# A change to a kernel

A Trainium2 kernel in raw Bass. Each change is traced through the code before it is run; then its result is given, and at the end why.

## The inputs

From the reference program:

~~~python
kernel_name = 'mk_audio_tower_d1_tok_audfeat4096_r4_b67b80'
~~~

The reference program's inputs, by name, type and shape:

~~~text
x: float32 [32, 256, 256]
L0_tok_W_proj: float32 [1024, 1024]
L0_tok_b_proj: float32 [1024]
L0_tok_ln_g: float32 [1024]
L0_tok_ln_b: float32 [1024]
L0_tok_W_wgen: float32 [1024, 40]
L0_tok_b_wgen: float32 [40]
L0_tok_W_ff: float32 [1024, 1024]
L0_tok_b_ff: float32 [1024]
L0_attn_w_qkv: float32 [1536, 1024]
L0_attn_b_qkv: float32 [1536]
L0_attn_w_o: float32 [1024, 512]
L0_attn_b_o: float32 [1024]
L0_ffn_up: float32 [16, 64, 256]
L0_ffn_down: float32 [16, 256, 64]
L0_ffn_perm: int32 [1024]
~~~

## The kernel

This version passes the check below. Parts that the changes do not touch are left out, as marked.

~~~python
import concourse.bass as bass
from concourse import mybir
from contextlib import ExitStack
BATCH, FRAMES, CHANNELS, STRIDE = 32, 256, 256, 4
SEQ = FRAMES // STRIDE
D = CHANNELS * STRIDE
TOKENS = BATCH * SEQ
P = 128
KB = D // P
N = 512
CH = TOKENS // N
TILES = N // P
TAPS, CONV_HEADS = 5, 8
LOGITS = TAPS * CONV_HEADS
# ... lines 15 to 17 left out
FF_HEADS, FF_IN, FF_MID = 16, 64, 256
FFB = 2 * FF_MID // P
# ... lines 20 to 25 left out
UNITS = TILES * CONV_HEADS
def audio_tower(nc, x_t, w_proj, w_ff, w_gen, w_qkv_t, w_o_t, up, down, vecs, perm, *outs):
# ... lines 28 to 33 left out
    stat_s = nc.dram_tensor("stat_s", [2 * CH, 2, N], F32, kind="Internal").ap()
    band_s = nc.dram_tensor("band_s", [UNITS * BAND], F32, kind="Internal").ap()
    ctx = ExitStack()
    with ctx:
        base = (nc.sbuf_base + 63) // 64 * 64
        def place(name, shape, dt, at):
            return nc.alloc_sbuf_tensor_at(name, shape, dt, offset=base + at)
        def sem(name):
            return ctx.enter_context(nc.semaphore(name))
        KIB = 1024
        R1, R2, CONST = 0, 64 * KIB, 128 * KIB
        STAGE = CONST + 7 * KIB
        LNT = STAGE + 8 * KIB
        E = LNT + 10 * KIB
# ... lines 48 to 65 left out
        stage = place("stage", [P, 4, N], F32, STAGE)
# ... lines 67 to 110 left out
        xc_l = place("xc_l", [P, KB, N], F32R, E + 16 * KIB)
        qk = place("qk", [P, 2, N], F32, E + 32 * KIB)
        pr = place("pr", [P, 2, N], F32, E + 40 * KIB)
        pt = place("pt", [P, 2, N], F32, E + 44 * KIB)
        vo = place("vo", [P, N], F32, E + 52 * KIB)
        wo_h = place("wo_h", [P, PAIRS, D], F32R, R2)
        wo_l = place("wo_l", [P, PAIRS, D], F32R, R2 + 16 * KIB)
        vs_h = place("vs_h", [P, PAIRS, N], F32R, R1)
        vs_l = place("vs_l", [P, PAIRS, N], F32R, R1 + 8 * KIB)
        vs = place("vs", [P, PAIRS, N], F32, E + 16 * KIB)
        vs0 = place("vs0", [P, PAIRS, N], F32, LNT)
# ... lines 122 to 129 stand in the diff
        hg = place("hg", [P, 2 * KB, N], F32, R2 + 16 * KIB)
# ... lines 131 to 138 stand in the diff
        masks_ok = sem("masks_ok")
        stage_ld = [sem(f"stage_ld{i}") for i in range(4)]
        w_hi = sem("w_hi")
        w_lo_v = sem("w_lo_v")
        w_lo_g = sem("w_lo_g")
        wg_ok = sem("wg_ok")
        zero_ok, band_zeroed = sem("zero_ok"), sem("band_zeroed")
        a_ld = [sem(f"a_ld{k}") for k in range(KB)]
        a_hi, a_lo, a_used, a_mm, a_ev = (sem(s) for s in ("a_hi", "a_lo", "a_used", "a_mm", "a_ev"))
        a_st = [sem(f"a_st{g}") for g in range(2)]
        ln_pool, ln_mean, ln_d, ln_sq, ln_var, ln_std, ln_rstd = (
            sem(s) for s in ("ln_pool", "ln_mean", "ln_d", "ln_sq", "ln_var", "ln_std", "ln_rstd"))
        st_copied, mean_st, rstd_st = sem("st_copied"), sem("mean_st"), sem("rstd_st")
        b_ld, y_cent = sem("b_ld"), sem("y_cent")
        y_scaled, y_b, yr_hi, yr_lo, yr_used, lg_ev, lgt_mm = (
            sem(s) for s in ("y_scaled", "y_b", "yr_hi", "yr_lo", "yr_used", "lg_ev", "lgt_mm"))
        sm5, exp5, skewed = (sem(s) for s in ("sm5", "exp5", "skewed"))
        band_ld = [sem(f"band_ld{i}") for i in range(2)]
        yt_mm, at_mm, yt_ev, ar_ev = (
            sem(s) for s in ("yt_mm", "at_mm", "yt_ev", "ar_ev"))
        cv_mm, cv_hi, cv_lo, ff_mm, ff_ev, ff_add = (
            sem(s) for s in ("cv_mm", "cv_hi", "cv_lo", "ff_mm", "ff_ev", "ff_add"))
        res_ld = [sem(f"res_ld{i}") for i in range(2)]
        fo_st = [sem(f"fo_st{i}") for i in range(4)]
        c_ld, xc_sc, xc_hi, xc_lo, xc_used = (sem(s) for s in ("c_ld", "xc_sc", "xc_hi", "xc_lo", "xc_used"))
        v_mm, v_ev, qk_mm, q_ev, k_ev = (
            sem(s) for s in ("v_mm", "v_ev", "qk_mm", "q_ev", "k_ev"))
        s_mm, s_masked, s_max, s_sub, s_exp, s_sum, s_rec, s_norm = (
            sem(s) for s in ("s_mm", "s_masked", "s_max", "s_sub", "s_exp", "s_sum", "s_rec", "s_norm"))
        pt_mm, pt0_ev, pt1_ev, pv_mm, vo_ev, vo_st = (
            sem(s) for s in ("pt_mm", "pt0_ev", "pt1_ev", "pv_mm", "vo_ev", "vo_st"))
        vs_ld, vs_hi, vs_lo, vs_used, o_mm, o_ev = (
# ... lines 171 to 180 stand in the diff
                    e.wait_ge(s, c * per + k)
            else:
                e.wait_ge(s, c * per + k)
        def chunks(e, first, last, body):
            body(first)
            if last - first > 1:
                with e.Fori(first + 1, last) as c:
                    body(c)
# ... lines 189 to 193 left out
        def weight_units():
            units = []
# ... lines 196 to 199 left out
            for half in range(2):
                for k in range(KB):
                    cols = slice(half * N, half * N + N)
                    units.append((w_ff[k * P:(k + 1) * P, cols], wf_h[:, k, cols], wf_l[:, k, cols], "g"))
            for k in range(KB):
                units.append((w_qkv_t[k * P:(k + 1) * P, 2 * PART:3 * PART], wv_h[:, k, :], wv_l[:, k, :], "v"))
            for k in range(KB):
                for col, h, l, who in ((0, wq_h, wq_l, "g" if k < 4 else "v"), (1, wk_h, wk_l, "v")):
                    units.append((w_qkv_t[k * P:(k + 1) * P, col * PART:(col + 1) * PART],
                                  h[:, k, :], l[:, k, :], who))
            for half in range(2):
                for k in range(PAIRS):
                    cols = slice(half * N, half * N + N)
# ... lines 213 to 220 stand in the diff
            return units
        units = weight_units()
        U_PROJ, U_FF, U_V, U_QK, U_O, U_DN, U_UP, U_END = 0, 16, 32, 40, 56, 64, 68, 72
        lo_before = [[sum(1 for u in units[:n] if u[3] == who) for n in range(len(units) + 1)] for who in "vg"]
# ... lines 225 to 229 left out
        def unit_load(e, u):
# ... lines 231 to 233 left out
            src = units[u][0]
            if U_DN <= u < U_UP:
                for i in range(4):
                    e.dma_start(stage[:, u % 4, i * P:(i + 1) * P].rearrange("p (b d) -> p b d", b=2),
                                src[:, i]).then_inc(stage_ld[u % 4], 16)
            else:
                dst = stage[:, u % 4, :]
                if u >= U_UP:
                    for i in range(2):
                        for s in range(2):
                            e.dma_start(stage[64 * s:64 * s + 64, u % 4, i * FF_MID:(i + 1) * FF_MID],
                                        up[4 * (u - U_UP) + 2 * i + s]).then_inc(stage_ld[u % 4], 16)
                else:
                    e.dma_start(dst, src).then_inc(stage_ld[u % 4], 16)
        def slot_count(u):
            return sum(16 * (4 if v >= U_DN else 1) for v in range(u % 4, u + 1, 4))
        def unit_views(u):
            st = stage[:, u % 4, :]
            if u < U_DN:
# ... lines 253 to 276 stand in the diff
            pe.matmul(o, wh, xh, start=start, stop=False)
            pe.matmul(o, wh, xl, start=False, stop=False)
            return pe.matmul(o, wl, xh, start=False, stop=stop)
        def ln_sum_pool(g, L, blk):
            g.tensor_tensor(acc[:, :], blk(0), blk(1), ALU.add).then_inc(ln_pool, 1)
            for k in range(2, KB):
                since(g, ln_pool, L, 14, k - 1)
                g.tensor_tensor(acc[:, :], acc[:, :], blk(k), ALU.add).then_inc(ln_pool, 1)
# ... lines 285 to 288 left out
        def ln_center_dve(v, L, k, src, dst):
            if k == 0:
                since(v, ln_mean, L, 1, 1)
            v.tensor_tensor(dst, src, bank[LN_BANK][:, :], ALU.subtract).then_inc(ln_d, 1)
# ... lines 293 to 299 left out
        def ln_var_add(g, L, k):
            since(g, ln_sq, L, 8, k + 1)
            if k > 1:
                since(g, ln_pool, L, 14, 7 + k - 1)
            t = squares(L)
            g.tensor_tensor(vacc[:, :], t[:, 0, :] if k == 1 else vacc[:, :], t[:, k % 2, :],
                            ALU.add).then_inc(ln_pool, 1)
# ... lines 307 to 325 left out
        def stat_copy_act(act, L, S):
            since(act, mean_st, S - 1, 16, 16)
            since(act, ln_d, L - 1, 8, 8)
            since(act, ln_mean, L, 1, 1)
            act.activation(mean_t[:, :], bank[LN_BANK][:, :], ACT.Copy).then_inc(st_copied, 1)
# ... lines 331 to 336 left out
        def stat_square_act(act, L, k):
            since(act, ln_d, L, 8, k + 1)
            act.activation(sq[:, k % 2, :], sq[:, k % 2, :], ACT.Square).then_inc(ln_sq, 1)
        def stat_mean_pe(pe, L):
            since(pe, ln_pool, L, 14, 7)
            pe.matmul(bank[LN_BANK][:, :], mean_w[:, :], acc[:, :], start=True, stop=True).then_inc(ln_mean, 1)
        def stat_var_pe(pe, L, S, b=LN_BANK):
            since(pe, ln_pool, L, 14, 14)
            since(pe, st_copied, S, 1, 1)
            for t in range(TILES):
                tokens = vacc[:, :].rearrange("q (p t) -> q t p", t=TILES)[:, t, :]
                mm = pe.matmul(bank[b][:, t:t + 1], tokens, mean_w[:, 0:1],
                               start=True, stop=True)
            mm.then_inc(ln_var, 1)
        def stat_std_act(act, L, b=LN_BANK):
            since(act, ln_var, L, 1, 1)
            S = L - CH if isinstance(L, int) and L >= 2 * CH else L
            since(act, rstd_st, S - 1, 16, 16)
            act.activation(rstd4[:, :], bank[b][:, 0:TILES], ACT.Sqrt, bias=eps[:, 0:1]).then_inc(ln_std, 1)
        def stat_recip_dve(v, L):
            since(v, ln_std, L, 1, 1)
            v.reciprocal(rstd4[:, :], rstd4[:, :]).then_inc(ln_rstd, 1)
        block = ctx.enter_context(nc.Block())
        @block.sync
        def _(sp):
# ... lines 362 to 388 left out
            def b_load(n):
# ... lines 390 to 399 left out
                dst = db0 if n == 0 else db
# ... lines 401 to 403 left out
            def band_skew(n):
# ... lines 405 to 409 left out
                dst = band_s.rearrange("(u n) -> u n", u=UNITS)[:, 0:P * (P + 1)]
                dst = dst.rearrange("u (t n) -> t u n", t=P)[:, :, 0:TAPS]
                sp.dma_start(dst, wk5[:, :, :]).then_inc(skewed, 16)
            def band_load(n):
# ... lines 414 to 418 left out
                src = band_s.rearrange("(u n) -> u n", u=UNITS)[:, TAPS - 1:TAPS - 1 + P * P]
                src = src.rearrange("u (p n) -> p u n", p=P)
                dst = band0 if n == 0 else band
                for i in range(2):
                    part = slice(i * UNITS // 2, (i + 1) * UNITS // 2)
# ... lines 424 to 506 left out
            for c in range(CH):
# ... lines 508 to 511 left out
                for m in range(PAIRS):
# ... lines 513 to 515 left out
                    if c + 1 == CH and m == 0:
                        for u in range(U_O + 4, U_DN):
                            unit_load(sp, u)
                    if c + 1 == CH and m == 1:
                            h2_load(0)
                            for u in range(U_DN, U_UP):
                                unit_load(sp, u)
            vs_load(1)
            h2_load(1)
            for u in range(U_UP, U_END):
                unit_load(sp, u)
# ... lines 527 to 536 stand in the diff
                if c > 0:
                    stat_store(CH + c - 1, 0)
                for g in range(2):
                    sp.wait_ge(o_ev, 8 * c + 4 * g + 4)
                    sp.dma_start(h2_s[c][g * 4 * P:(g + 1) * 4 * P, :].rearrange("(k p) n -> p k n", p=P),
                                 h2[c % 2][:, 4 * g:4 * g + 4, :]).then_inc(o_st[c % 2][g], 16)
                if c > 0 and c + 1 < CH:
                    h2_load(c + 1)
                if c > 0:
                    stat_store(CH + c - 1, 1)
# ... lines 547 to 557 stand in the diff
                g.memset(t[:, :], value).then_inc(masks_ok, 1)
            g.wait_ge(masks_ok, 7)
            g.affine_select(out=ident[:, :], in_=ident[:, :], compare_op=ALU.not_equal, fill=1.0, base=0,
                            pattern=[[-1, P]], channel_multiplier=1).then_inc(masks_ok, 1)
            for s in range(P // SEQ):
                part = slice(s * SEQ, (s + 1) * SEQ)
                g.wait_ge(masks_ok, 8 + 3 * s)
                g.affine_select(out=valid[part, :], in_=valid[part, :], compare_op=ALU.is_ge, fill=0.0,
                                base=1 - TAPS, pattern=[[1, TAPS]], channel_multiplier=1).then_inc(masks_ok, 1)
                g.wait_ge(masks_ok, 9 + 3 * s)
                g.affine_select(out=maskf[part, part], in_=maskf[part, part], compare_op=ALU.is_gt, fill=0.0,
                                base=0, pattern=[[1, SEQ]], channel_multiplier=-1).then_inc(masks_ok, 1)
                g.wait_ge(masks_ok, 10 + 3 * s)
                g.memset(negs[part, part], MASKED).then_inc(masks_ok, 1)
            g.wait_ge(masks_ok, 14)
            g.tensor_copy(masked[:, :], maskf[:, :]).then_inc(masks_ok, 1)
            for part in range(2):
                g.wait_ge(masks_ok, 15 + part)
                g.affine_select(out=fold[:, :], in_=fold[:, :], compare_op=ALU.not_equal, fill=1.0,
                                base=-part * LOGITS, pattern=[[-1, LOGITS]], channel_multiplier=1).then_inc(masks_ok, 1)
# ... lines 578 to 589 left out
            for k in range(1, KB):
                g.wait_ge(ln_sq, 8 * (CH - 1) + k + 1)
                g.wait_ge(ln_pool, 14 * (CH - 1) + 7 + k - 1)
                g.tensor_tensor(vacc[:, :], d3[:, 0, :] if k == 1 else vacc[:, :], d3[:, k, :],
                                ALU.add).then_inc(ln_pool, 1)
# ... lines 595 to 597 left out
            def b_add(c, m):
                since(g, ff_ev, c, 8, m + 1)
                since(g, res_ld[m % 2], c, 64, 16 * (m // 2 + 1))
                g.tensor_tensor(fo[m % 4][:, :], fo[m % 4][:, :], res[:, m % 2, :], ALU.add).then_inc(ff_add, 1)
# ... lines 602 to 615 left out
            for u in range(U_V, U_O):
                if units[u][3] == "g":
                    unit_lo(g, u)
            with g.Fori(1, CH) as n:
                c_sum(n)
                ln_var_pool(g, n + CH)
                since(g, ln_rstd, n + CH, 1, 1)
                for k in range(KB):
                    g.tensor_tensor(dc[:, k, :], dc[:, k, :], rstd[:, :], ALU.mult).then_inc(xc_sc, 1)
            g.wait_ge(v_mm, 4 * CH)
# ... lines 626 to 634 stand in the diff
                for k in range(1, SUM_SPLIT):
                    g.wait_ge(o_ev, 8 * c + k + 1)
                    stat_sum_pool(g, 2 * CH + c, k, lambda i: h2[c % 2][:, i, :])
            def gather(n, ks=range(KB)):
                for half in range(2):
# ... lines 640 to 688 stand in the diff
            def a_high(c, k):
                since(act, a_ld[k], c, 16, 16)
                released(act, c - 1, k, KB, a_used, a_mm)
                act.activation(xa_h[:, k, :], xs[:, k, :], ACT.Copy).then_inc(a_hi, 1)
# ... lines 693 to 698 left out
            act.activation(wg[:, :, 0, :], wg_raw[:, :, :], ACT.Copy).then_inc(wg_ok, 1)
# ... lines 700 to 724 left out
            def y_base(n, k):
# ... lines 726 to 728 left out
                src, dst = (db0, yb0) if isinstance(n, int) and n == 0 else (db, yb)
                act.activation(dst[:, k, :], src[:, k, :], ACT.Identity,
                               bias=vec[:, LN_B + k:LN_B + k + 1]).then_inc(y_b, 1)
            def y_high(n, k):
                since(act, yr_used, n, 8, k - 1)
                src = db0 if isinstance(n, int) and n == 0 else db
# ... lines 735 to 804 left out
            def b_step(c, ahead):
                first = isinstance(c, int) and c == 0
# ... lines 807 to 868 left out
            def vs_high(c, ks):
                for k in ks:
                    since(act, vs_ld, c, 16, 16)
                    released(act, c - 1, k, PAIRS, vs_used, o_mm)
                    src = vs0 if c == 0 else vs
                    act.activation(vs_h[:, k, :], src[:, k, :], ACT.Copy).then_inc(vs_hi, 1)
# ... lines 875 to 878 left out
            def c_step(c, ahead):
# ... lines 880 to 906 left out
                if not ahead:
                    for u in range(U_O + 4, U_DN):
                        unit_hi(act, u)
                c_pt(c, 2, PT_BANK if ahead else PT_LAST[0])
                c_softmax_exp(c, 3)
                if ahead:
# ... lines 913 to 919 stand in the diff
                if not ahead:
                    c_vals(c, 3)
            chunks(act, 0, CH - 1, lambda c: c_step(c, True))
            c_step(CH - 1, False)
            def xd_high(n, k):
                since(act, xd_sc, n, 8, k + 1)
                since(act, up_mm, n - 1, 32, 4 * k + 4)
                act.activation(xd_h[:, k, :], dd[:, k, :], ACT.Copy).then_inc(xd_hi, 1)
            for c in range(CH):
                if c > 0:
                    L = 2 * CH + c - 1
# ... lines 931 to 937 left out
                else:
                    for half in range(2):
                        act.wait_ge(o_st[0][half], 16 * (CH // 2))
                    xd_high(0, 0)
                    xd_high(0, 1)
                if c > 0:
                    stat_std_act(act, L, VAR_BANK)
                if c + 1 < CH:
                    vs_high(c + 1, [PAIRS - 1])
                if c == 1:
                    for u in range(U_UP, U_END):
# ... lines 949 to 977 stand in the diff
                since(v, a_hi, c, 8, k + 1)
                v.tensor_tensor(xa_l[:, k, :], xs[:, k, :], xa_h[:, k, :].bitcast(F32),
                                ALU.subtract).then_inc(a_lo, 1)
            for k in range(KB):
# ... lines 982 to 986 left out
            v.tensor_tensor(wg[:, :, 1, :], wg_raw[:, :, :], wg[:, :, 0, :].bitcast(F32), ALU.subtract).then_inc(wg_ok, 1)
# ... lines 988 to 997 left out
            def y_center(n, k):
# ... lines 999 to 1001 left out
                v.tensor_tensor(t[:, k, :], t[:, k, :], mt[:, :], ALU.subtract).then_inc(y_cent, 1)
            def y_scale(n, k):
                since(v, y_cent, n, 8, k + 1)
                t = db0 if isinstance(n, int) and n == 0 else db
                v.scalar_tensor_tensor(out=t[:, k, :], in0=t[:, k, :], scalar=vec[:, LN_G + k:LN_G + k + 1],
                                       in1=rt[:, :], op0=ALU.mult, op1=ALU.mult).then_inc(y_scaled, 1)
# ... lines 1008 to 1012 left out
            def y_low(n, k):
                since(v, y_b, n, 8, k + 1)
                since(v, yr_hi, n, 8, k + 1)
                src = yb0 if isinstance(n, int) and n == 0 else yb
                v.tensor_tensor(yr_l[:, k % 2, :], src[:, k, :], yr_h[:, k % 2, :].bitcast(F32),
                                ALU.subtract).then_inc(yr_lo, 1)
            def gates(n):
                since(v, lgt_mm, n, 1, 1)
                since(v, skewed, n - 1, 16, 16)
                per = [P, UNITS, TAPS]
# ... lines 1023 to 1106 left out
            def c_softmax_in(c, m):
                for j in range(2):
                    i = 2 * m + j + 1
                    S = bank[4 + j]
# ... lines 1111 to 1148 left out
            def o_low(c, ks):
                for k in ks:
                    since(v, vs_hi, c, 4, k + 1)
                    src = vs0 if c == 0 else vs
# ... lines 1153 to 1185 left out
            def o_evac(c, ms):
                for m in ms:
                    v.wait_ge(o_ld[c % 2][m // 4], 16 * (c // 2 + 1))
                    v.wait_ge(o_mm, 8 * c + m + 1)
                    v.scalar_tensor_tensor(out=h2[c % 2][:, m, :], in0=bank[m][:, :],
                                           scalar=vec[:, B_O + m:B_O + m + 1], in1=h2[c % 2][:, m, :],
                                           op0=ALU.add, op1=ALU.add).then_inc(o_ev, 1)
            def o_sum(c):
                for m in range(SUM_SPLIT, KB):
                    v.wait_ge(o_ev, 8 * c + m + 1)
                    v.wait_ge(ln_pool, 14 * (2 * CH + c) + m - 1)
                    v.tensor_tensor(acc[:, :], acc[:, :], h2[c % 2][:, m, :], ALU.add).then_inc(ln_pool, 1)
            def o_center(c, ks):
                for k in ks:
# ... lines 1200 to 1226 stand in the diff
                if c > 0:
                    o_center(c - 1, range(4))
                o_evac(c, A_GROUPS[0])
                for k in range(4, KB) if c > 0 else ():
                    o_center(c - 1, [k])
                    if c == CH - 1:
                        d_prep(0, [k - 4])
# ... lines 1234 to 1236 left out
                if c == CH - 1:
                    xd_low(0, 0)
                    xd_low(0, 1)
                o_evac(c, A_GROUPS[2])
                if c + 1 < CH:
                    o_low(c + 1, [PAIRS - 1])
                o_sum(c)
# ... lines 1244 to 1284 stand in the diff
            def a_group(c, g, k):
                ms = A_GROUPS[g]
                if k == 0:
                    since(pe, a_ev, c - 1, 8, ms[-1] + 1)
                    if g == 2 and isinstance(c, int) and c == CH - 1:
                        pe.wait_ge(st_copied, c)
                    elif g == 2:
# ... lines 1292 to 1296 left out
                for m in ms:
                    cols = slice(m * P, (m + 1) * P)
                    mm = split3(pe, bank[m][:, :], (wp_h[:, k, cols], wp_l[:, k, cols]),
                                (xa_h[:, k, :], xa_l[:, k, :]), k == 0, k == KB - 1)
                    if k == KB - 1:
                        mm.then_inc(a_mm, 1)
                if g == 2 and k < KB - 1:
                    mm.then_inc(a_used, 1)
# ... lines 1305 to 1320 left out
            def gate_block(n, k):
# ... lines 1322 to 1327 left out
                for whole in (True, False) if k == 0 else (False, True):
                    if whole:
                        mm = pe.matmul(bank[7][0:2 * LOGITS, :], wg[:, k, :, :], yr_h[:, k % 2, :],
                                       start=k == 0, stop=k == KB - 1)
                    else:
                        mm = pe.matmul(bank[7][0:LOGITS, :], wg[:, k, 0, :], yr_l[:, k % 2, :],
                                       start=False, stop=False)
                mm.then_inc(yr_used, 1)
            def gate_turn(n):
                for t in range(TILES):
                    mm = pe.matmul(bank[gate_turn_bank(n)][:, t * LOGITS:(t + 1) * LOGITS],
                                   lg[:, t * P:(t + 1) * P], fold[0:2 * LOGITS, :], start=True, stop=True)
                mm.then_inc(lgt_mm, 1)
            def turn(n, h):
                first = isinstance(n, int) and n == 0
# ... lines 1343 to 1353 left out
                for t in range(TILES):
                    mm = pe.transpose(bank[YT_BANK + h % 2][:, t * P:(t + 1) * P], y[:, h, t * P:(t + 1) * P],
# ... lines 1356 to 1361 left out
                for t in range(TILES):
                    mm = pe.transpose(bank[AT_BANK + h % 2][:, t * P:(t + 1) * P], b[:, h * TILES + t, :],
                                      ident[:, :])
                mm.then_inc(at_mm, 1)
            def conv(n, h):
# ... lines 1367 to 1372 left out
                for t in range(TILES):
                    cols = slice(t * P, (t + 1) * P)
                    mm = pe.matmul(bank[CV_BANK + h % 2][:, cols], yt[:, h % 2, cols], ar[:, h % 2, cols],
                                   start=True, stop=True)
                mm.then_inc(cv_mm, 1)
            def ff_group(c, g, k):
# ... lines 1379 to 1383 left out
                for m in ms:
                    cols = slice(m * P, (m + 1) * P)
                    mm = split3(pe, bank[m][:, :], (wf_h[:, k, cols], wf_l[:, k, cols]),
# ... lines 1387 to 1389 left out
            def b_step(c, ahead):
                first = isinstance(c, int) and c == 0
# ... lines 1392 to 1450 left out
            def c_values(c, ts, beside=None):
# ... lines 1452 to 1459 left out
                for k in range(KB):
# ... lines 1461 to 1465 left out
                    for t in ts:
                        cols = slice(t * P, (t + 1) * P)
                        mm = split3(pe, bank[t][:, :], (xc_h[:, k, cols], xc_l[:, k, cols]),
# ... lines 1469 to 1471 left out
            def c_qk(c, m, beside=None):
                first = isinstance(c, int) and c == 0
# ... lines 1474 to 1479 left out
                for k in range(KB):
# ... lines 1481 to 1484 left out
                    for i, (wh, wl) in enumerate(((wq_h, wq_l), (wk_h, wk_l))):
                        mm = split3(pe, bank[i][:, :], (wh[:, k, cols], wl[:, k, cols]),
# ... lines 1487 to 1493 left out
            def c_scores(c, m):
# ... lines 1495 to 1498 left out
                for t in range(TILES):
                    cols = slice(t * P, (t + 1) * P)
                    for j, r in enumerate(heads):
                        mm = pe.matmul(bank[4 + j][:, cols], qk[r, 0, cols], qk[r, 1, cols], start=True, stop=True)
                        if t == TILES - 1:
                            mm.then_inc(s_mm, 1)
            def c_turn(c, m, banks=PT_BANK):
                for j in range(2):
# ... lines 1507 to 1510 left out
                    for t in range(TILES):
                        cols = slice(t * P, (t + 1) * P)
                        mm = pe.transpose(bank[banks[j]][:, cols], pr[:, j, cols], ident[:, :])
                    mm.then_inc(pt_mm, 1)
            def c_mix(c, m, js=(0, 1)):
                for j in js:
# ... lines 1517 to 1519 left out
                    for t in range(TILES):
                        cols = slice(t * P, (t + 1) * P)
                        mm = pe.matmul(bank[7][:, cols], vv[:, t, m * P:(m + 1) * P], pt[:, j, cols],
# ... lines 1523 to 1555 left out
            def o_group(c, g, k):
# ... lines 1557 to 1567 left out
                for m in ms:
                    cols = slice(m * P, (m + 1) * P)
                    mm = split3(pe, bank[m][:, :], (wo_h[:, k, cols], wo_l[:, k, cols]),
# ... lines 1571 to 1573 left out
                if g == 2 and k < PAIRS - 1:
                    mm.then_inc(vs_used, 1)
# ... lines 1576 to 1602 left out
            def ff_up(c, a, blk):
                if blk == 0:
                    since(pe, xd_lo, c, 8, a + 1)
                since(pe, gelu_ok, c, 32, 4 * a + 2 * blk - 2)
                cols = slice(blk * P, (blk + 1) * P)
                halves = [slice(FF_IN * j, FF_IN * (j + 1)) for j in range(2)]
                passes = ((up_h, xd_h), (up_h, xd_l), (up_l, xd_h))
                for n, (w, x) in enumerate(passes):
                    for j, r in enumerate(halves):
                        mm = pe.matmul(bank[2 * blk + j][:, :], w[r, a, cols], x[r, a, :],
# ... lines 1613 to 1638 stand in the diff
                if blk == VAR_BANK // 2:
# ... lines 1640 to 1647 stand in the diff
TURN_AFTER = [6, 8]
# ... lines 1649 to 1658 stand in the diff
    return 0 if isinstance(n, int) and n == 0 else 7
def kernel(**inputs):
    import numpy as np
    import concourse.bacc as bacc
# ... lines 1663 to 1682 left out
    for name, v in arrays.items():
        v = np.ascontiguousarray(v)
        given[name] = v
        args.append(nc.dram_tensor(name, v.shape, mybir.dt.from_np(v.dtype), kind="ExternalInput").ap())
    for c in range(CH):
        args.append(nc.dram_tensor(f"out_{c}", (D, N), mybir.dt.float32, kind="ExternalOutput").ap())
# ... lines 1689 to 1692 left out
~~~

## The check

Each version is built for the chip and then run in the instruction-level simulator with its race detector on. The run must end, and the outputs must be finite and agree with the reference within bounds. A version can fail by a data race, a semaphore race, a deadlock, NaN or inf, wrong values, a read of memory that it has not written, or a refusal by the build. The simulator fills memory that was never written with NaN and refuses most reads of bytes that still belong to an earlier tile.

## Change 1, to the kernel above

~~~diff
--- before.py
+++ after.py
@@ -122,8 +122,10 @@
         h2 = [place(f"h2_{i}", [P, KB, N], F32, E + 32 * i * KIB) for i in range(2)]
         up_h = place("up_h", [P, KB, FF_MID], F32R, R1 + 16 * KIB)
         up_l = place("up_l", [P, KB, FF_MID], F32R, R1 + 24 * KIB)
-        dn_h = place("dn_h", [P, KB * FFB, P], F32R, R1 + 32 * KIB)
-        dn_l = place("dn_l", [P, KB * FFB, P], F32R, R1 + 48 * KIB)
+        at = R1 + 32 * KIB
+        dn_h = place("dn_h", [P, KB * 2 * len(SPLIT), P], F32R, at) if SPLIT else None
+        dn_l = place("dn_l", [P, KB * 2 * len(SPLIT), P], F32R, at + 8 * KIB * len(SPLIT)) if SPLIT else None
+        dn_f = place("dn_f", [P, KB * 2 * len(PLAIN), P], F32, at + 16 * KIB * len(SPLIT)) if PLAIN else None
         gt = place("gt", [P, FFB, N], F32, R2)
         g_h = place("g_h", [P, FFB, N], F32R, R2 + 8 * KIB)
         g_l = place("g_l", [P, FFB, N], F32R, R1)
@@ -131,8 +133,8 @@
         dd = place("dd", [P, KB, N], F32, R2 + 48 * KIB)
         xd_h = place("xd_h", [P, KB, N], F32R, E)
         xd_l = place("xd_l", [P, KB, N], F32R, E + 16 * KIB)
-        mtd = place("mtd", [P, N], F32, E + 48 * KIB)
-        rtd = place("rtd", [P, N], F32, E + 50 * KIB)
+        mtd = [place(f"mtd{i}", [P, N], F32, at) for i, at in enumerate((E + 48 * KIB, R1 + 8 * KIB))]
+        rtd = [place(f"rtd{i}", [P, N], F32, at) for i, at in enumerate((E + 50 * KIB, R1 + 10 * KIB))]
         bank = [ctx.enter_context(nc.psum_tensor(f"bank{i}", [P, N], F32)) for i in range(8)]
         LN_BANK = 6
         const_ld = sem("const_ld")
@@ -171,10 +173,12 @@
             sem(s) for s in ("vs_ld", "vs_hi", "vs_lo", "vs_used", "o_mm", "o_ev"))
         o_ld = [[sem(f"o_ld{i}{g}") for g in range(2)] for i in range(2)]
         o_st = [[sem(f"o_st{i}{g}") for g in range(2)] for i in range(2)]
-        d_ld, d_cent = sem("d_ld"), sem("d_cent")
-        g_ld, xd_sc, xd_hi, xd_lo = (sem(s) for s in ("g_ld", "xd_sc", "xd_hi", "xd_lo"))
-        up_mm, gelu_ok, g_hi, g_lo, g_used, d_ev, d_st, dn_zero = (
-            sem(s) for s in ("up_mm", "gelu_ok", "g_hi", "g_lo", "g_used", "d_ev", "d_st", "dn_zero"))
+        d_ld, d_cent = [sem(f"d_ld{i}") for i in range(2)], sem("d_cent")
+        xd_sc, xd_hi, xd_lo = (sem(s) for s in ("xd_sc", "xd_hi", "xd_lo"))
+        g_ld = [[sem(f"g_ld{i}{k}") for k in range(KB)] for i in range(2)]
+        d_st = [sem(f"d_st{k}") for k in range(KB)]
+        up_mm, gelu_ok, g_hi, g_lo, g_used, d_ev, dn_zero = (
+            sem(s) for s in ("up_mm", "gelu_ok", "g_hi", "g_lo", "g_used", "d_ev", "dn_zero"))
         def since(e, s, c, per, k):
             if isinstance(c, int):
                 if c * per + k > 0:
@@ -213,8 +217,7 @@
                     units.append((w_o_t[k * P:(k + 1) * P, cols], wo_h[:, k, cols], wo_l[:, k, cols], "g"))
             for head in range(0, FF_HEADS, 4):
                 src = down[head:head + 4].rearrange("h (b p) d -> p h b d", p=P)
-                sl = slice(2 * head, 2 * head + 8)
-                units.append((src, dn_h[:, sl, :], dn_l[:, sl, :], "g"))
+                units.append((src, None, None, "g"))
             for k in range(0, KB, 2):
                 src = up[2 * k:2 * k + 4].rearrange("(a s) d m -> (s d) a m", s=2)
                 units.append((src, up_h[:, k:k + 2, :], up_l[:, k:k + 2, :], "g"))
@@ -253,24 +256,28 @@
                 return [(st, units[u][1], units[u][2])]
             if u >= U_UP:
                 return [(st.rearrange("p (a m) -> p a m", a=2), units[u][1], units[u][2])]
-            v4 = st.rearrange("p (a s b d) -> p a s b d", a=2, s=2, b=2)
-            out_views = []
-            for s in range(2):
-                h, l = (t.rearrange("p (a s b) (c d) -> p a s b c d", a=2, s=2, c=2)[:, :, s, :, s, :]
-                        for t in (units[u][1], units[u][2]))
-                out_views.append((v4[:, :, s], h, l))
-            return out_views
+            return [(dn_stage(u, s), dn_part(dn_h, SPLIT, u, s), dn_part(dn_l, SPLIT, u, s)) for s in SPLIT]
+        def dn_stage(u, s):
+            return stage[:, u % 4, :].rearrange("p (a s b d) -> p a s b d", a=2, s=2, b=2)[:, :, s]
+        def dn_part(t, kinds, u, s):
+            per = 4 * len(kinds)
+            part = t[:, per * (u - U_DN):per * (u - U_DN + 1), :]
+            return part.rearrange("p (a s b) (c d) -> p a s b c d", a=2, b=2, c=2)[:, :, kinds.index(s), :, s, :]
         def unit_hi(act, u):
             act.wait_ge(stage_ld[u % 4], slot_count(u))
-            for i, (st, h, _) in enumerate(unit_views(u)):
+            for st, h, _ in unit_views(u):
                 ins = act.activation(h, st, ACT.Copy)
+            if U_DN <= u < U_UP and not SPLIT:
+                ins = act.activation(dn_part(dn_f, PLAIN, u, 0), dn_stage(u, 0), ACT.Copy)
             ins.then_inc(w_hi, 1)
         def unit_lo(e, u):
             e.wait_ge(w_hi, u + 1)
             e.wait_ge(stage_ld[u % 4], slot_count(u))
             s = w_lo_v if units[u][3] == "v" else w_lo_g
-            for i, (st, h, l) in enumerate(unit_views(u)):
+            for st, h, l in unit_views(u):
                 ins = e.tensor_tensor(l, st, h.bitcast(F32), ALU.subtract)
+            if U_DN <= u < U_UP and 1 in PLAIN:
+                ins = e.tensor_copy(dn_part(dn_f, PLAIN, u, 1), dn_stage(u, 1))
             ins.then_inc(s, 1)
         def split3(pe, o, w_hl, x_hl, start, stop):
             (wh, wl), (xh, xl) = w_hl, x_hl
@@ -527,10 +534,12 @@
             def d_stat_load(n):
                 sp.wait_ge(mean_st, 16 * (CH + n + 1))
                 sp.wait_ge(rstd_st, 16 * (CH + n + 1))
-                if n > 0:
-                    sp.wait_ge(xd_sc, 8 * n)
-                sp.dma_start(mtd[:, :], stat_s[CH + n, 0].partition_broadcast(P)).then_inc(d_ld, 16)
-                sp.dma_start(rtd[:, :], stat_s[CH + n, 1].partition_broadcast(P)).then_inc(d_ld, 16)
+                if n == 1:
+                    sp.wait_ge(o_mm, 8 * CH)
+                if n >= 2:
+                    sp.wait_ge(xd_sc, 8 * (n - 1))
+                sp.dma_start(mtd[n % 2][:, :], stat_s[CH + n, 0].partition_broadcast(P)).then_inc(d_ld[n % 2], 16)
+                sp.dma_start(rtd[n % 2][:, :], stat_s[CH + n, 1].partition_broadcast(P)).then_inc(d_ld[n % 2], 16)
             for c in range(CH):
                 if 1 <= c < CH - 1:
                     vs_load(c + 1)
@@ -547,11 +556,12 @@
                 if c == 1:
                     d_stat_load(0)
             d_stat_load(1)
+            d_stat_load(2)
             stat_store(2 * CH - 1, 0)
             stat_store(2 * CH - 1, 1)
-            for n in range(2, CH):
-                d_stat_load(n)
-            sp.wait_ge(d_st, 16 * KB * CH)
+            d_stat_load(3)
+            for k in range(KB):
+                sp.wait_ge(d_st[k], 16 * CH)
         @block.gpsimd
         def _(g):
             for t, value in ((ident, 0.0), (mean_w, 1.0 / D), (eps, EPS), (valid, 1.0), (maskf, 1.0), (negs, OTHER), (fold, 0.0)):
@@ -626,9 +636,9 @@
             for u in range(U_O, U_DN):
                 unit_lo(g, u)
             g.wait_ge(qk_mm, 8 * CH)
-            g.memset(dn_h[:, :, :].bitcast(F32), 0.0).then_inc(dn_zero, 1)
-            g.memset(dn_l[:, :, :].bitcast(F32), 0.0).then_inc(dn_zero, 1)
-            g.wait_ge(dn_zero, 2)
+            for part in [x[:, :, :].bitcast(F32) for x in (dn_h, dn_l) if SPLIT] + [dn_f[:, :, :] for _ in PLAIN[:1]]:
+                g.memset(part, 0.0).then_inc(dn_zero, 1)
+            g.wait_ge(dn_zero, DN_PARTS)
             for u in range(U_DN, U_UP):
                 unit_lo(g, u)
             def o_sum(c):
@@ -640,49 +650,41 @@
                     g.wait_ge(o_st[n % 2][half], 16 * (n // 2 + 1))
                 if n == 1:
                     g.wait_ge(o_mm, 8 * CH)
-                    g.wait_ge(g_ld, 16 * KB)
-                if n >= 2:
-                    g.wait_ge(d_st, 16 * KB * (n - 1))
                 for k in ks:
+                    if n >= 2:
+                        g.wait_ge(d_st[k], 16 * (n - 1))
                     g.indirect_dma_start(out=hg[:, hg_block(n) + k, :], out_offset=None, in_=h2_s[n],
                                          in_offset=bass.IndirectOffsetOnAxis(ap=rows[:, k:k + 1], axis=0))\
-                     .then_inc(g_ld, 16)
+                     .then_inc(g_ld[n % 2][k], 16)
             def scatter(c, k):
                 g.wait_ge(d_ev, 8 * c + k + 1)
                 g.indirect_dma_start(out=outs[c],
                                      out_offset=bass.IndirectOffsetOnAxis(ap=rows[:, k:k + 1], axis=0),
-                                     in_=hg[:, hg_block(c) + k, :], in_offset=None).then_inc(d_st, 16)
+                                     in_=hg[:, hg_block(c) + k, :], in_offset=None).then_inc(d_st[k], 16)
             g.wait_ge(const_ld, 32)
             o_sum(0)
             for c in range(1, CH):
                 if c == 2:
                     gather(0, range(4))
                 if c == 3:
-                    g.wait_ge(g_ld, 64)
                     gather(0, range(4, KB))
                 ln_var_pool(g, 2 * CH + c - 1)
                 o_sum(c)
                 if c == 1:
                     for u in range(U_UP, U_END):
                         unit_lo(g, u)
-            def d_scale(n, k):
-                g.wait_ge(d_cent, 8 * n + k + 1)
-                g.tensor_tensor(dd[:, k, :], dd[:, k, :], rtd[:, :], ALU.mult).then_inc(xd_sc, 1)
             gather(1)
-            for c in range(CH):
-                if c > 0 and c + 1 < CH:
-                    gather(c + 1)
-                for a in range(KB + 1):
-                    if c == 0:
-                        for k in STAT_AT.get(a, ()):
-                            if k > 0:
-                                ln_var_add(g, 3 * CH - 1, k)
-                    if c + 1 < CH:
-                        for k in XD_PREP.get(a, ()):
-                            d_scale(c + 1, k)
-                    if a > 0:
-                        scatter(c, a - 1)
-            g.wait_ge(d_st, 16 * KB * CH)
+            for s in range(CH * KB + 1):
+                k = s - STAT_FROM
+                if 0 < k < KB:
+                    ln_var_add(g, 3 * CH - 1, k)
+                if s > 0:
+                    scatter((s - 1) // KB, (s - 1) % KB)
+                n, k = divmod(s - GATHER_AFTER, KB)
+                if 0 <= n < CH - 2:
+                    gather(n + 2, [k])
+            for k in range(KB):
+                g.wait_ge(d_st[k], 16 * CH)
         @block.scalar
         def _(act):
             act.dma_start(wg_raw[:, :, :], w_gen.rearrange("(k p) n -> p k n", p=P)).then_inc(wg_ok, 16)
@@ -913,7 +915,7 @@
                     c_qk(c + 1, 0)
                 c_vals(c, 2)
                 if not ahead:
-                    act.wait_ge(dn_zero, 2)
+                    act.wait_ge(dn_zero, DN_PARTS)
                     for u in range(U_DN, U_UP):
                         unit_hi(act, u)
                 c_pt(c, 3, PT_BANK if ahead else PT_LAST[1])
@@ -949,29 +951,32 @@
                         unit_hi(act, u)
             def gelus(c, a):
                 for i in range(FFB):
-                    since(act, up_mm, c, 32, 4 * a + i + 1)
-                    since(act, g_lo, c, 32, 4 * a + i - 3)
+                    act.wait_ge(up_mm, 32 * c + 4 * a + i + 1)
+                    if 4 * (8 * c + a) >= 4:
+                        if i % 2 in SPLIT:
+                            act.wait_ge(g_lo, halves_done(8 * c + a - 1, i))
+                        else:
+                            act.wait_ge(g_used, 4 * (8 * c + a - 1) + i + 1)
                     act.activation(gt[:, i, :], bank[i][:, :], ACT.Gelu).then_inc(gelu_ok, 1)
-                    since(act, gelu_ok, c, 32, 4 * a + i + 1)
-                    since(act, g_used, c, 32, 4 * a + i - 3)
-                    act.activation(g_h[:, i, :], gt[:, i, :], ACT.Copy).then_inc(g_hi, 1)
-            def d_step(c, ahead):
-                first = isinstance(c, int) and c == 0
-                for a in range(KB):
-                    gelus(c, a)
-                    if first:
-                        if a == 2:
-                            stat_copy_act(act, 3 * CH - 1, 2 * CH - 1)
-                        for k in STAT_AT.get(a - 1, ()):
-                            stat_square_act(act, 3 * CH - 1, k)
-                        for k in XD_FIRST.get(a, ()):
-                            xd_high(0, k)
-                if first:
-                    for k in STAT_AT[KB - 1]:
-                        stat_square_act(act, 3 * CH - 1, k)
-                    stat_std_act(act, 3 * CH - 1)
-            chunks(act, 0, CH - 1, lambda c: d_step(c, True))
-            d_step(CH - 1, False)
+                    if i % 2 in SPLIT:
+                        act.wait_ge(gelu_ok, 32 * c + 4 * a + i + 1)
+                        if 8 * c + a > 0:
+                            act.wait_ge(g_used, 4 * (8 * c + a - 1) + i + 1)
+                        act.activation(g_h[:, i, :], gt[:, i, :], ACT.Copy).then_inc(g_hi, 1)
+            L = 3 * CH - 1
+            for s in range(CH * KB):
+                gelus(s // KB, s % KB)
+                for k in XD_FIRST.get(s, ()):
+                    xd_high(0, k)
+                n, k = divmod(s - PREP_AFTER, KB)
+                if 0 <= n < CH - 1:
+                    xd_high(n + 1, k)
+                if s == 2:
+                    stat_copy_act(act, L, 2 * CH - 1)
+                if 0 <= s - STAT_FROM < KB:
+                    stat_square_act(act, L, s - STAT_FROM)
+                if s == STAT_FROM + KB:
+                    stat_std_act(act, L)
         @block.vector
         def _(v):
             def a_low(c, k):
@@ -1200,27 +1205,22 @@
                     stat_center(v, 2 * CH + c, CH + c, k, h2[c % 2][:, k, :])
             def d_prep(n, ks):
                 for k in ks:
-                    if k == 0 and isinstance(n, int) and n == 0:
-                        v.wait_ge(g_ld, 64)
-                        v.wait_ge(d_ld, 32)
-                    elif k == 0:
-                        since(v, g_ld, n, 16 * KB, 16 * KB)
-                        since(v, d_ld, n, 32, 32)
-                    elif k == 4 and isinstance(n, int) and n == 0:
-                        v.wait_ge(g_ld, 128)
-                    since(v, xd_lo, n - 1, 8, k + 1)
-                    since(v, xd_hi, n - 1, 8, k + 1)
-                    if isinstance(n, int):
-                        dst, src, mean = dd[:, k, :], hg[:, hg_block(n) + k, :], mtd[:, :]
-                    else:
-                        dst, src, mean = dd[:, k:k + 1, :], hg[:, bass.ds(hg_block(n) + k, 1), :], mtd[:, :].unsqueeze(1)
-                    v.tensor_tensor(dst, src, mean, ALU.subtract).then_inc(d_cent, 1)
-                for k in ks if isinstance(n, int) and n == 0 else ():
-                    v.wait_ge(d_cent, k + 1)
-                    v.tensor_tensor(dd[:, k, :], dd[:, k, :], rtd[:, :], ALU.mult).then_inc(xd_sc, 1)
+                    v.wait_ge(g_ld[n % 2][k], 16 * (n // 2 + 1))
+                    v.wait_ge(d_ld[n % 2], 32 * (n // 2 + 1))
+                    if n > 0:
+                        v.wait_ge(xd_lo, 8 * (n - 1) + k + 1)
+                        v.wait_ge(xd_hi, 8 * (n - 1) + k + 1)
+                    v.tensor_tensor(dd[:, k, :], hg[:, hg_block(n) + k, :], mtd[n % 2][:, :],
+                                    ALU.subtract).then_inc(d_cent, 1)
+                for k in ks:
+                    d_scale(n, k)
+            def d_scale(n, k):
+                v.wait_ge(d_cent, 8 * n + k + 1)
+                v.tensor_tensor(dd[:, k, :], dd[:, k, :], rtd[n % 2][:, :], ALU.mult).then_inc(xd_sc, 1)
             def xd_low(n, k):
                 since(v, xd_sc, n, 8, k + 1)
                 since(v, xd_hi, n, 8, k + 1)
+                since(v, up_mm, n - 1, 32, 4 * k + 4)
                 v.tensor_tensor(xd_l[:, k, :], dd[:, k, :], xd_h[:, k, :].bitcast(F32),
                                 ALU.subtract).then_inc(xd_lo, 1)
             for c in range(CH):
@@ -1244,41 +1244,38 @@
                 if 0 < c < CH - 1:
                     stat_recip_dve(v, 2 * CH + c - 1)
             def d_add(c, a):
-                since(v, g_used, c, 32, 4 * a + 4)
-                if isinstance(c, int):
-                    dst, src = hg[:, hg_block(c) + a, :], bank[4 + a % 2][:, :]
-                else:
-                    dst, src = hg[:, bass.ds(hg_block(c) + a, 1), :], bank[4 + a % 2][:, :].unsqueeze(1)
-                v.tensor_tensor(dst, src, dst, ALU.add).then_inc(d_ev, 1)
-            def d_step(c, ahead):
-                first = isinstance(c, int) and c == 0
-                for a in range(KB):
-                    for i in range(FFB):
-                        since(v, g_hi, c, 32, 4 * a + i + 1)
-                        v.tensor_tensor(g_l[:, i, :], gt[:, i, :], g_h[:, i, :].bitcast(F32),
-                                        ALU.subtract).then_inc(g_lo, 1)
-                    if a >= 1:
-                        d_add(c, a - 1)
-                    elif not first:
-                        d_add(c - 1, KB - 1)
-                    if first:
-                        o_center(CH - 1, STAT_AT.get(a, ()))
-                        for k in XD_FIRST.get(a, ()):
-                            xd_low(0, k)
-                        d_prep(0, [k + 2 for k in XD_FIRST.get(a, ()) if k + 2 < KB])
-                        if a == 0:
-                            stat_recip_dve(v, 3 * CH - 2)
-                    if ahead:
-                        d_prep(c + 1, XD_PREP.get(a, ()))
-                        for k in XD_SPLIT.get(a, ()):
-                            since(v, xd_sc, c + 1, 8, k + 1)
-                            since(v, up_mm, c, 32, 4 * k + 4)
-                            v.tensor_copy(xd_h[:, k, :], dd[:, k, :]).then_inc(xd_hi, 1)
-                            xd_low(c + 1, k)
-                if first:
+                v.wait_ge(g_used, 32 * c + 4 * a + 4)
+                dst = hg[:, hg_block(c) + a, :]
+                v.tensor_tensor(dst, bank[4 + a % 2][:, :], dst, ALU.add).then_inc(d_ev, 1)
+            def g_low(c, a, i):
+                v.wait_ge(g_hi, halves_done(8 * c + a, i))
+                if 8 * c + a > 0:
+                    v.wait_ge(g_used, 4 * (8 * c + a - 1) + i + 1)
+                v.tensor_tensor(g_l[:, i, :], gt[:, i, :], g_h[:, i, :].bitcast(F32), ALU.subtract).then_inc(g_lo, 1)
+            for s in range(CH * KB):
+                c, a = divmod(s, KB)
+                parts = [i for i in range(FFB) if i % 2 in SPLIT]
+                for i in parts[:len(parts) // 2]:
+                    g_low(c, a, i)
+                if s > 0:
+                    d_add((s - 1) // KB, (s - 1) % KB)
+                n, k = divmod(s - PREP_AFTER, KB)
+                if 0 <= n < CH - 1:
+                    d_prep(n + 1, [k])
+                for i in parts[len(parts) // 2:]:
+                    g_low(c, a, i)
+                n, k = divmod(s - PREP_AFTER - 1, KB)
+                if 0 <= n < CH - 1:
+                    xd_low(n + 1, k)
+                for k in XD_FIRST.get(s, ()):
+                    xd_low(0, k)
+                d_prep(0, [k + 2 for k in XD_FIRST.get(s, ()) if k + 2 < KB])
+                if s == 0:
+                    stat_recip_dve(v, 3 * CH - 2)
+                if 0 <= s - STAT_FROM < KB:
+                    o_center(CH - 1, [s - STAT_FROM])
+                if s == STAT_FROM + KB:
                     stat_recip_dve(v, 3 * CH - 1)
-            chunks(v, 0, CH - 1, lambda c: d_step(c, True))
-            d_step(CH - 1, False)
             d_add(CH - 1, KB - 1)
         @block.tensor
         def _(pe):
@@ -1613,26 +1610,20 @@
                                        start=n == 0, stop=n == len(passes) - 1)
                 mm.then_inc(up_mm, 2)
             def ff_down(c, a, i):
-                since(pe, g_lo, c, 32, 4 * a + i + 1)
-                if i == 0:
-                    since(pe, d_ev, c, 8, a - 1)
-                n = FFB * a + 2 * (i % 2) + i // 2
-                mm = split3(pe, bank[4 + a % 2][:, :], (dn_h[:, n, :], dn_l[:, n, :]),
-                            (g_h[:, i, :], g_l[:, i, :]), i == 0, i == FFB - 1)
+                head, blk = i % 2, i // 2
+                if i == 0 and 8 * c + a > 1:
+                    pe.wait_ge(d_ev, 8 * c + a - 1)
+                o = bank[4 + a % 2][:, :]
+                if head in SPLIT:
+                    pe.wait_ge(g_lo, halves_done(8 * c + a, i))
+                    n = 2 * len(SPLIT) * a + 2 * SPLIT.index(head) + blk
+                    mm = split3(pe, o, (dn_h[:, n, :], dn_l[:, n, :]), (g_h[:, i, :], g_l[:, i, :]),
+                                i == 0, i == FFB - 1)
+                else:
+                    pe.wait_ge(gelu_ok, 32 * c + 4 * a + i + 1)
+                    n = 2 * len(PLAIN) * a + 2 * PLAIN.index(head) + blk
+                    mm = pe.matmul(o, dn_f[:, n, :], gt[:, i, :], start=i == 0, stop=i == FFB - 1)
                 mm.then_inc(g_used, 1)
-            def d_step(c, ahead):
-                for a in range(KB):
-                    for blk in range(2):
-                        if a + 1 < KB:
-                            ff_up(c, a + 1, blk)
-                        elif ahead:
-                            ff_up(c + 1, 0, blk)
-                        ff_down(c, a, 2 * blk)
-                        ff_down(c, a, 2 * blk + 1)
-                    if isinstance(c, int) and c == 0 and a == 1:
-                        stat_mean_pe(pe, 3 * CH - 1)
-                if isinstance(c, int) and c == 0:
-                    stat_var_pe(pe, 3 * CH - 1, 2 * CH - 1)
             pe.wait_ge(o_ev, 8 * (CH - 1) + 4)
             wait_units(pe, U_END)
             for blk in range(2):
@@ -1640,8 +1631,17 @@
                     pe.wait_ge(ln_std, 3 * CH - 1)
                 ff_up(0, 0, blk)
             pe.wait_ge(o_ev, 8 * CH)
-            chunks(pe, 0, CH - 1, lambda c: d_step(c, True))
-            d_step(CH - 1, False)
+            for s in range(CH * KB):
+                c, a = divmod(s, KB)
+                for blk in range(2):
+                    if s + 1 < CH * KB:
+                        ff_up((s + 1) // KB, (s + 1) % KB, blk)
+                    ff_down(c, a, 2 * blk)
+                    ff_down(c, a, 2 * blk + 1)
+                if s == 1:
+                    stat_mean_pe(pe, 3 * CH - 1)
+                if s == STAT_FROM + KB - 1:
+                    stat_var_pe(pe, 3 * CH - 1, 2 * CH - 1)
 A_GROUPS = [(0, 1, 2), (3, 4, 5), (6, 7)]
 YT_BANK, AT_BANK, CV_BANK = 0, 2, 4
 GATES_AT = [{0: (0,), 1: (1, 2), 2: (3, 4), 3: (5, 6), 4: (7,)}, {4: (0, 1), 5: (2, 3), 6: (4, 5), 7: (6, 7)}]
@@ -1649,10 +1649,12 @@
 PT_BANK, PT_LAST = (2, 3), ((6, 3), (6, 7))
 SUM_SPLIT = 5
 VAR_BANK = 3
-XD_PREP = {3: (0, 1), 4: (2, 3), 5: (4, 5), 6: (6, 7)}
 XD_FIRST = {0: (2, 3), 1: (4, 5), 2: (6, 7)}
-STAT_AT = {2: (0, 1), 4: (2, 3), 5: (4,), 6: (5,), 7: (6, 7)}
-XD_SPLIT = {4: (0, 1), 5: (2, 3), 6: (4, 5), 7: (6, 7)}
+SPLIT, PLAIN = (0,), (1,)
+DN_PARTS = 2 * (len(SPLIT) > 0) + (len(PLAIN) > 0)
+PREP_AFTER, STAT_FROM, GATHER_AFTER = 3, 5, 4
+def halves_done(s, i):
+    return 2 * len(SPLIT) * s + len(SPLIT) * (i // 2) + SPLIT.index(i % 2) + 1
 def hg_block(n):
     return (n + 1) % 2 * KB
 def gate_turn_bank(n):
~~~

### Trace

1. Hunks in order.
   - dn_h and dn_l shrink, and dn_f (F32) is added in R1. mtd and rtd become pairs, the second at R1+8K and R1+10K.
   - Semaphores: d_ld[2], g_ld[2][8] and d_st[8] replace single ones.
   - DN units carry no views. dn_stage and dn_part are added; unit_hi and unit_lo change.
   - SP: d_stat_load waits and their order.
   - GpSimd: three memsets against DN_PARTS, per-k gather and scatter, and one flat loop; d_scale leaves this engine.
   - ACT: flat loop, with gelu and g_h waits by head kind.
   - DVE: d_prep and d_scale, xd_low, d_add, g_low and a flat loop.
   - PE: ff_down with a plain fp32 branch, and a flat loop.
   - Constants: SPLIT=(0,), PLAIN=(1,), DN_PARTS=3, PREP_AFTER=3, STAT_FROM=5, GATHER_AFTER=4, halves_done.

2. Space, with CH=4, KB=8, FFB=4. dn_h is 16 x 128 x 4 = 8 KiB at R1+32K, dn_l is at R1+40K, and dn_f is at R1+48K, ending at R1+56K. The old pair ended at R1+64K, so this is smaller. mtd[1] and rtd[1] fill R1+8K..12K; g_l ends at R1+8K and up_h starts at R1+16K. The overlap among the printed tensors is vs_l, at R1+8K..16K. Its last readers are the o matmuls, and `if n == 1: sp.wait_ge(o_mm, 8 * CH)` stands before that write. The `at` inside the comprehension has its own scope. The printed names come to about 142 semaphores, below the 256 on the core that the Trainium skill gives, of which some are reserved.

3. Are the down weights placed where PE reads them? For unit u, `per` is 4 and the part is rows 4(u-64)..+4, viewed as (a=2, s=1, b=2) and (c=2, d=64). Index `kinds.index(s)` is 0 and the column half is s, giving [p, a, b, d]; dn_stage has the same shape. PE reads n = 2a+blk with a in 0..7. Pair 3 is in unit 65: 4*1 + 2*1 + b = 6+b, and n = 6+blk. These agree for dn_h, dn_l and dn_f. Head 1 sits in columns 64..127 of dn_f, with zeros from the memset elsewhere.

4. Who writes dn_f before PE reads it? GpSimd does: the memset increments dn_zero, `g.wait_ge(dn_zero, DN_PARTS)` waits for 3, and three memsets exist. Then `e.tensor_copy(dn_part(dn_f, ...))` is the last instruction of unit_lo and carries the increment. The tensor_tensor before it has none. The Trainium skill says each Q7 core takes instructions in order and that an instruction completes only when all eight cores are done, so the later completion covers the earlier one. Stage is read by both before w_lo_g rises. ACT waits for 3 too. The body of wait_units is left out; its call with U_END is printed.

5. Is the plain matmul legal? dn_f and gt are both F32, N is 512, and the output is one bank. In bank 4+a%2 the order is i=0 (split, start), i=1 plain, i=2 split, i=3 plain with stop. Only the first matmul starts the group, so the sum over four blocks accumulates as the PSUM rules require.

6. Gelu buffers, counts by step s=8c+a. g_hi and g_lo rise by 2 a step; g_used and gelu_ok rise by 4.
   - s=0: g_hi is 1 after i=0 and 2 after i=2; halves_done(0,0)=1 and halves_done(0,2)=2.
   - s=10: the waits are 21 and 22. s=31: 63 and 64, the totals.
   - gt[i] rewritten: split waits g_lo of s-1 (DVE's read); plain waits g_used 4(s-1)+i+1 (PE's read). ACT's own read for g_h is covered by that g_lo wait too, since g_low waits for g_hi first.
   - g_h rewritten: DVE's read is covered by that g_lo wait, PE's by g_used. g_l has its g_used wait in g_low.
   - PE reads gt after gelu_ok 4s+i+1, and g_l after g_lo, which implies g_h.

   Could a cycle form? ff_up(s+1, blk) needs gelu_ok 4s+2blk+2, which is gelus of step s only. ff_down(s,2) needs g_low(s,2), which on DVE follows d_add(s-1), and that needs g_used 4s from the previous step. Each link points at the same step earlier in the chain or at a lower step.

7. Output banks. ff_down at s>1 waits for d_ev s-1, that is d_add(s-2), which last read that bank. Banks 0..3 are protected by gelu_ok. Bank 6 holds the statistics and is outside both sets.

8. xd buffers. DVE d_prep order: n=0 k=0..3 before the loop, 4,5 at s=0, 6,7 at s=1; then (1,k) at s=3+k, (2,k) at 11+k, (3,k) at 19+k. So d_cent and xd_sc stay in count order. ACT xd_high(1,0) at s=3 needs xd_sc 9, given at DVE s=3 before g_low(3,2); DVE reached it needing only g_hi for i=0. xd_low(1,0) at s=4 needs xd_hi 9, from ACT s=3. ff_up(1,0) is issued at PE s=7. Overwrites of xd_h and xd_l wait for up_mm 32(n-1)+4k+4, now on both engines. dd is rewritten only after xd_lo and xd_hi of n-1.

9. Means. d_ld[0] reaches 32 for n=0 and 64 for n=2; d_ld[1] does the same for 1 and 3. Can n=2 overwrite mtd[0] early? It waits for xd_sc 8, after all subtractions and scalings of n=0; n=3 waits for 16. Does SP stall there with stat_store(7) queued behind it? xd_sc 8 comes at DVE s=1, and chunk 7's mean is copied only at ACT s=2. d_stat_load(2) needs mean_st and rstd_st 112, which the loop stores supply, using the DVE reciprocal at s=0. d_stat_load(3) needs store 7: std at ACT s=13, reciprocal at DVE s=13. Its first user is DVE s=19. No wait runs backward.

10. Gathers. gather(2,k) is at GpSimd s=4+k and waits d_st[k] 16, from scatter(0,k) issued at s=k+1. gather(3,k) is at s=12+k and waits 32, from scatter(1,k) at s=9+k. DVE uses them at 11+k and 19+k. Could two in-flight DMAs fill one wait, as the Trainium skill warns? gather(2,k) sees 16 before scatter(1,k) is issued. On g_ld, gather(2,k) follows d_st[k], d_ev and the DVE wait of n=0. The last waits want 64, which needs all four scatters. The removed `g.wait_ge(g_ld, ...)` lines served the shared counter only.

11. Late statistics. PE mean at s=1, ACT copy at s=2, then DVE o_center k, ACT square k and GpSimd add at s=5+k, up to s=12. GpSimd step 12 places the add before scatter(11). PE's variance follows ff_down of s=12 and needs ln_pool 14*11+14; ACT, DVE and GpSimd reach step 12 from ff_up issued at PE s=11, so they finish it. gather(2,0..1), needed by DVE at s=11 and 12, were issued at GpSimd s=4 and 5. The stat_center body is left out; its calls keep order. h2[1] at E+32K..48K is overwritten by nothing printed in that span.

12. Weighing. No fault was met. The riskiest new access is the load into mtd[1] and rtd[1] over vs_l, closed by `sp.wait_ge(o_mm, 8 * CH)`; next is the plain read of gt by PE, closed by the g_used wait in gelus. The left-out uses of wait_units and stat_center remain a small doubt. The forecast is that the version passes.

Verdict before the run: it passes the check (chance of passing: 87 in 100).

### Result

The version passed the check. It also gave the right result on a Trainium2 chip.

## Why change 1 passed

A near version failed with a semaphore race:

~~~text
SemaphoreRace: DVE (I-5291) waits for semaphore $215 g_ld4 >= 16, which can be met by Pool (I-1418) (incremented it to 16) and also by Pool (I-1476) (incremented it to 32): on hardware the wait may pass after either.
~~~

From that version to this one:

~~~diff
--- before.py
+++ after.py
@@ -176,5 +176,6 @@
         d_ld, d_cent = [sem(f"d_ld{i}") for i in range(2)], sem("d_cent")
         xd_sc, xd_hi, xd_lo = (sem(s) for s in ("xd_sc", "xd_hi", "xd_lo"))
-        g_ld, d_st = [sem(f"g_ld{k}") for k in range(KB)], [sem(f"d_st{k}") for k in range(KB)]
+        g_ld = [[sem(f"g_ld{i}{k}") for k in range(KB)] for i in range(2)]
+        d_st = [sem(f"d_st{k}") for k in range(KB)]
         up_mm, gelu_ok, g_hi, g_lo, g_used, d_ev, dn_zero = (
             sem(s) for s in ("up_mm", "gelu_ok", "g_hi", "g_lo", "g_used", "d_ev", "dn_zero"))
@@ -655,5 +656,5 @@
                     g.indirect_dma_start(out=hg[:, hg_block(n) + k, :], out_offset=None, in_=h2_s[n],
                                          in_offset=bass.IndirectOffsetOnAxis(ap=rows[:, k:k + 1], axis=0))\
-                     .then_inc(g_ld[k], 16)
+                     .then_inc(g_ld[n % 2][k], 16)
             def scatter(c, k):
                 g.wait_ge(d_ev, 8 * c + k + 1)
@@ -1205,5 +1206,5 @@
             def d_prep(n, ks):
                 for k in ks:
-                    v.wait_ge(g_ld[k], 16 * (n + 1))
+                    v.wait_ge(g_ld[n % 2][k], 16 * (n // 2 + 1))
                     v.wait_ge(d_ld[n % 2], 32 * (n // 2 + 1))
                     if n > 0:
~~~

The easiest place to break is the gather counter. `gather(1)` waits for `o_st` and `o_mm`, but for no DVE wait on chunk 0's gather of block 4. That wait, `d_prep(0, ...)` for k=4, sits in DVE's step s=0.

With one `g_ld[k]` for all chunks, gathers 0 and 1 could both be in flight on it. The message says so: `g_ld4 >= 16` can be met by Pool I-1418 (to 16) or I-1476 (to 32), likely `gather(0)` and `gather(1)` of block 4.

Here `.then_inc(g_ld[n % 2][k], 16)` puts them on separate semaphores, and DVE waits `16 * (n // 2 + 1)`. The next gather on the same one, `gather(2, [k])`, waits `d_st[k]` 16. That comes from `scatter(0, k)`, which waits `d_ev` k+1, raised after DVE's `d_prep(0, [k])`. `gather(3, [k])` waits 32 likewise.

In the kernel before the change, `g.wait_ge(g_ld, 64)` and `g.wait_ge(g_ld, 16 * KB)` on GpSimd held back later gathers on the shared counter.

The deciding rule, in both the message and the Trainium skill's DMA page: two DMAs in flight must not share a semaphore on which a wait counts only the earlier one, as the later one's increments can fill the earlier one's count.

The trace in hindsight. Step 10 decided it: it followed `gather(2,k)` back through `d_st[k]` and `d_ev` to DVE's wait for n=0. It did not ask about gathers 0 and 1, which for block 4 only the parity index separates, and step 12 ranked other accesses as riskier.

Step 8 is false: "DVE reached it needing only g_hi for i=0". Before `xd_sc` 9, DVE at s=3 also waits for `g_used` 9 and 12, `g_ld[1][0]` 16, `d_ld[1]` 32, and `xd_lo` and `xd_hi` at 1. None of these closes a cycle.

Step 4 rested on the left-out `wait_units` and step 11 on `stat_center`. The result settles both doubts for this version, on the chip as well.

To carry over. When a change drops the issuer's own waits on a shared DMA counter and splits that counter, check for each wait that counts only the earlier DMAs on its semaphore that the next DMA on it is issued only after the consumer has passed that wait, or after the counted increments have all arrived.
